# Final layer norm of the later FFN pieces: standard deviation on the scalar engine, reciprocal, shift and one tile per piece on the vector engine

A Trainium2 kernel in raw Bass, reviewed for correctness before it was run.

## The reference

~~~python
import numpy as np
import jax
import jax.numpy as jnp
def _softmax(x, axis=-1):
    return jax.nn.softmax(x, axis=axis)
def _gelu(x):
    return jax.nn.gelu(x, approximate=True)
def _silu(x):
    return jax.nn.silu(x)
def _sigmoid(x):
    return jax.nn.sigmoid(x)
def _layernorm(x, axis=-1, eps=1e-05):
    m = jnp.mean(x, axis=axis, keepdims=True)
    v = jnp.var(x, axis=axis, keepdims=True)
    return (x - m) / jnp.sqrt(v + eps)
def _scatter_add(tgt, idx, src, axis=0):
    return tgt.at[idx].add(src)
def _segment_sum(src, seg, n):
    return jax.ops.segment_sum(src, seg, n)
kernel_name = 'mk_seq_postln_d1_jaxref_r8_7f47a7'
def setup_inputs(seed: int=0):
    np.random.seed(seed)
    _w = jnp.asarray
    def _L0_attn_setup():
        import jax, jax.numpy as jnp
        import numpy as np
        import math
        D_MODEL, HEADS, KQ = (128, 16, 64)
        B, S = (4, 256)
        key = jax.random.key(seed)
        k0, k1, k2, k3, k4 = jax.random.split(key, 5)
        scale = D_MODEL ** (-0.5)
        return {'x_BSE': jax.random.normal(k0, (B, S, D_MODEL), dtype=jnp.float32), 'w_q': jax.random.normal(k1, (D_MODEL, HEADS, KQ), dtype=jnp.float32) * scale, 'w_k': jax.random.normal(k2, (D_MODEL, HEADS, KQ), dtype=jnp.float32) * scale, 'w_v': jax.random.normal(k3, (D_MODEL, HEADS, KQ), dtype=jnp.float32) * scale, 'w_o': jax.random.normal(k4, (D_MODEL, HEADS, KQ), dtype=jnp.float32) * scale}
    _L0_attn_in = _L0_attn_setup()
    def _L0_ffn_setup():
        import jax, jax.numpy as jnp
        import numpy as np
        D_MODEL = 128
        EXPANSION = 4
        D_HIDDEN = D_MODEL * EXPANSION
        NUM_STAGES = int(np.log2(D_HIDDEN))
        def butterfly(y, weights, dim):
            lead = y.shape[:-1]
            for stage in range(weights.shape[0]):
                s = 2 ** stage
                nb = dim // (2 * s)
                yr = y.reshape(*lead, nb, 2, s)
                a = yr[..., 0, :]
                b = yr[..., 1, :]
                w = weights[stage].reshape(nb, s, 2, 2)
                na = w[..., 0, 0] * a + w[..., 0, 1] * b
                nb2 = w[..., 1, 0] * a + w[..., 1, 1] * b
                y = jnp.stack([na, nb2], axis=-2).reshape(*lead, dim)
            return y
        key = jax.random.key(seed)
        ks = jax.random.split(key, 6)
        B, S = (4, 256)
        x = jax.random.normal(ks[0], (B, S, D_MODEL), jnp.float32)
        W_exp = jax.random.normal(ks[1], (D_MODEL, D_HIDDEN), jnp.float32) * 0.02
        b_exp = jnp.zeros((D_HIDDEN,), jnp.float32)
        up_weights = jax.random.normal(ks[2], (NUM_STAGES, D_HIDDEN // 2, 2, 2), jnp.float32) * 0.02
        up_bias = jnp.zeros((D_HIDDEN,), jnp.float32)
        down_weights = jax.random.normal(ks[3], (NUM_STAGES, D_HIDDEN // 2, 2, 2), jnp.float32) * 0.02
        W_con = jax.random.normal(ks[4], (D_HIDDEN, D_MODEL), jnp.float32) * 0.02
        b_con = jnp.zeros((D_MODEL,), jnp.float32)
        down_bias = jnp.zeros((D_MODEL,), jnp.float32)
        return dict(x=x, W_exp=W_exp, b_exp=b_exp, up_weights=up_weights, up_bias=up_bias, down_weights=down_weights, W_con=W_con, b_con=b_con, down_bias=down_bias)
    _L0_ffn_in = _L0_ffn_setup()
    _d = {'L0_attn_x_BSE': _L0_attn_in['x_BSE'], 'L0_attn_w_q': _L0_attn_in['w_q'], 'L0_attn_w_k': _L0_attn_in['w_k'], 'L0_attn_w_v': _L0_attn_in['w_v'], 'L0_attn_w_o': _L0_attn_in['w_o'], 'L0_ffn_W_exp': _L0_ffn_in['W_exp'], 'L0_ffn_b_exp': _L0_ffn_in['b_exp'], 'L0_ffn_up_weights': _L0_ffn_in['up_weights'], 'L0_ffn_up_bias': _L0_ffn_in['up_bias'], 'L0_ffn_down_weights': _L0_ffn_in['down_weights'], 'L0_ffn_W_con': _L0_ffn_in['W_con'], 'L0_ffn_b_con': _L0_ffn_in['b_con'], 'L0_ffn_down_bias': _L0_ffn_in['down_bias']}
    _x0 = _d['L0_attn_x_BSE']
    _d['L0_attn_x_BSE'] = jax.random.normal(jax.random.fold_in(jax.random.key(seed), 1), (4, 1024, 128), dtype=_x0.dtype)
    del _x0
    return _d
def reference(L0_attn_x_BSE, L0_attn_w_q, L0_attn_w_k, L0_attn_w_v, L0_attn_w_o, L0_ffn_W_exp, L0_ffn_b_exp, L0_ffn_up_weights, L0_ffn_up_bias, L0_ffn_down_weights, L0_ffn_W_con, L0_ffn_b_con, L0_ffn_down_bias):
    def _L0_attn_ref(x_BSE, w_q, w_k, w_v, w_o):
        import jax, jax.numpy as jnp
        import numpy as np
        import math
        D_MODEL, HEADS, KQ = (128, 16, 64)
        B, S = (4, 256)
        q_BSHK = jnp.einsum('BSE,EHK->BSHK', x_BSE, w_q)
        k_BMHK = jnp.einsum('BSE,EHK->BSHK', x_BSE, w_k)
        v_BMHK = jnp.einsum('BSE,EHK->BSHK', x_BSE, w_v)
        Kq = q_BSHK.shape[-1]
        logits_BSHM = jnp.einsum('BSHK,BMHK->BSHM', q_BSHK, k_BMHK) / math.sqrt(Kq)
        Sdim = logits_BSHM.shape[1]
        qpos = jnp.arange(Sdim)[:, None]
        mpos = jnp.arange(Sdim)[None, :]
        mask = jnp.where(qpos >= mpos, 0.0, -jnp.inf)[None, :, None, :]
        probs_BSHM = jax.nn.softmax(logits_BSHM + mask, axis=3)
        out_BSHK = jnp.einsum('BSHM,BMHK->BSHK', probs_BSHM, v_BMHK)
        return jnp.einsum('BSHK,EHK->BSE', out_BSHK, w_o)
    def _L0_ffn_ref(x, W_exp, b_exp, up_weights, up_bias, down_weights, W_con, b_con, down_bias):
        import jax, jax.numpy as jnp
        import numpy as np
        D_MODEL = 128
        EXPANSION = 4
        D_HIDDEN = D_MODEL * EXPANSION
        NUM_STAGES = int(np.log2(D_HIDDEN))
        def butterfly(y, weights, dim):
            lead = y.shape[:-1]
            for stage in range(weights.shape[0]):
                s = 2 ** stage
                nb = dim // (2 * s)
                yr = y.reshape(*lead, nb, 2, s)
                a = yr[..., 0, :]
                b = yr[..., 1, :]
                w = weights[stage].reshape(nb, s, 2, 2)
                na = w[..., 0, 0] * a + w[..., 0, 1] * b
                nb2 = w[..., 1, 0] * a + w[..., 1, 1] * b
                y = jnp.stack([na, nb2], axis=-2).reshape(*lead, dim)
            return y
        h = jnp.einsum('bsd,dh->bsh', x, W_exp) + b_exp
        h = butterfly(h, up_weights, D_HIDDEN)
        h = jax.nn.gelu(h + up_bias, approximate=False)
        h = butterfly(h, down_weights, D_HIDDEN)
        y = jnp.einsum('bsh,hd->bsd', h, W_con) + b_con
        return y + down_bias
    x = L0_attn_x_BSE
    x = _layernorm(x + _L0_attn_ref(x, L0_attn_w_q, L0_attn_w_k, L0_attn_w_v, L0_attn_w_o), axis=-1)
    x = _layernorm(x + _L0_ffn_ref(x, L0_ffn_W_exp, L0_ffn_b_exp, L0_ffn_up_weights, L0_ffn_up_bias, L0_ffn_down_weights, L0_ffn_W_con, L0_ffn_b_con, L0_ffn_down_bias), axis=-1)
    return x
_drawn_inputs = setup_inputs
def setup_inputs(seed=0):
    import zlib
    import numpy as np
    out = dict(_drawn_inputs(seed))
    spreads = {'L0_ffn_b_exp': (0.0, 0.1),
     'L0_ffn_up_bias': (0.0, 0.1),
     'L0_ffn_b_con': (0.0, 0.1),
     'L0_ffn_down_bias': (0.0, 0.1)}
    factors = {}
    for name, (base, spread) in spreads.items():
        noise = np.random.default_rng([zlib.crc32(name.encode()), seed]).standard_normal(out[name].shape)
        drawn = base * np.exp(spread * noise) if base else spread * noise
        out[name] = jnp.asarray(drawn.astype(out[name].dtype))
    for name, factor in factors.items():
        out[name] = (out[name] * factor).astype(out[name].dtype)
    return out
~~~

## The kernel before

This version passed the check below.

Parts that the change does not touch are left out, as marked.

~~~python
from contextlib import ExitStack
import concourse.bass as bass
from concourse import mybir
from concourse.alu_op_type import AluOpType as ALU
ACT = mybir.ActivationFunctionType
F32 = mybir.dt.float32
F32R = mybir.dt.float32r
AX_X = mybir.AxisListType.X
P = 128
B, S, D = 4, 1024, 128
H, K = 16, 64
PAIRS = H // 2
UNITS = B * PAIRS
TILES = S // P
CH = 512
CHUNKS = S // CH
TPC = CH // P
HID = 512
HT = HID // P
STAGES = 9
BLOCK_STAGES = 7
DOWN_LAG = 4
EPS = 1e-5
LOWEST = -3.0e38
STEPS = [(qc, kt) for qc in range(CHUNKS) for kt in range(TPC * (qc + 1))]
NS = len(STEPS)
START = [max(0, kt * P - qc * CH) for qc, kt in STEPS]
DIAG = [kt >= TPC * qc for qc, kt in STEPS]
ND = sum(DIAG)
SUMS = [(2 if START[s] else 1) if STEPS[s][1] == 1 else int(STEPS[s][1] > 1) for s in range(NS)]
NA = sum(SUMS)
PRING = 9
LAST_OF = [max(s for s in range(NS) if STEPS[s][0] == qc) for qc in range(CHUNKS)]
FIRST_OF = [min(s for s in range(NS) if STEPS[s][0] == qc) for qc in range(CHUNKS)]
# ... lines 35 to 40 left out
PV_AFTER = {1: [-5, -4, -3, -2, -1], 8: [0, 1, 2, 3], 9: [4, 5, 6]}
PV_LEFT = [s + NS for ss in PV_AFTER.values() for s in ss if s < 0]
assert sorted(s % NS for ss in PV_AFTER.values() for s in ss) == list(range(NS))
MAXES = [("max", ((h, 0, 0), (h, 1, 0))) for h in range(2)]
# ... lines 45 to 49 left out
BETWEEN, BEHIND, LATE = range(3)
FILL = [[[], [], []] for _ in range(NS)]
# ... lines 52 to 62 left out
COMPOSE_AFTER = [4, 5, 9]
RECIP_AFTER = 2
SCALE_AFTER = 6
OUT_AT = ((11, 1), (11, 2))
FILLERS = [(s, place, f) for s in range(NS) for place in range(3) for f in FILL[s][place]]
EARLY = ("proj", 0, 0)
LAST_PROJ = ("proj", 1, 1)
assert sum(f[0] == "max" for _, _, f in FILLERS) == len(MAXES)
STAGE_UNIT = [1 + 5 * n // 3 for n in range(2 * STAGES + 1)]
COMPOSE = {}
# ... lines 73 to 77 left out
NWORK, BLK = 4, 32
LAY_UNITS = TILES // 2
LAY_AT = (8, 2)
ONCE_AT = {("wo", 0): (1, 3, 2), ("wo", 1): (1, 6, 2), ("bias", 0): (0, 9, 2), ("con", 0): (0, 10, 2)}
EARLY_GROUPS = 2 * (B - 1)
LAST_NORM_AT = (1, 1)
LAST_RECIP, LAST_SCALE = 1, 3
FFN_PIECES = [(g * TPC, (g + 1) * TPC) for g in range(B * CHUNKS - 1)]
FFN_PIECES += [(B * TILES - TPC, B * TILES - 2), (B * TILES - 2, B * TILES)]
ACT_RESULTS = 3
X1_AT = {("x1", g): (UNITS - 1, g + 2 + 4 * (g > 2), 2) for g in range(EARLY_GROUPS)} | {("w2", 0): (UNITS - 1, 11, 2)}
NORMALISE_AT = {t: ((t // TILES + 1) * PAIRS + 3 + t % TILES, 10) for t in range((B - 2) * TILES)}
NORMALISE_AT |= {t: ((B - 1) * PAIRS + 3 + t % TILES // 2, 9 + t % 2) for t in range((B - 2) * TILES, (B - 1) * TILES)}
DEVIATION_AT = {(b + 1) * PAIRS + 2: b for b in range(B - 1)}
OUT_BACK = {0: 1, 1: 2}
# ... lines 93 to 114 left out
PREFETCH = [("proj", 0, 0), ("v", 0), ("proj", 1, 0), ("proj", 0, 1), ("v", 1), ("proj", 1, 1)] + MAXES + [("proj", 0, 0)]
SCHEDULE, NUMBER, n = [], {}, len(PREFETCH)
for u in range(UNITS):
    SCHEDULE.append([])
    for s, place, f in unit_fillers(u):
        SCHEDULE[u].append((s, place, f, n))
        NUMBER[u, f] = n
        n += 1
NUMBER |= {(-1 - (i == len(PREFETCH) - 1) * 0, f): i for i, f in enumerate(PREFETCH[:-1])}
NUMBER |= {(-2, EARLY): 0, (-1, EARLY): len(PREFETCH) - 1}
LAST_NORM, LAST_OUT = n, n + 1
def fillers_at(u, s, place):
    return [(f, n) for at, p, f, n in SCHEDULE[u] if (at, p) == (s, place)]
NSC = 2
assert 2 * NS % NSC == 0 and LAST_PROJ in PREFETCH
def butterfly_op(eng, y, sides, w, stage, rows, part):
# ... lines 131 to 133 left out
    terms = [w[:, :, :, :, i] if rows else w[:, :, :, i, :] for i in range(2)]
    if sides is None:
        sides = terms
    else:
# ... lines 138 to 140 left out
    src = pairs[:, :, :, part:part + 1].broadcast_to([y.shape[0], width // 2 // s, s, 2])
    return eng.tensor_tensor(sides[part], src, terms[part], ALU.mult)
def post_norm_layer(nc, x, w_q, w_k, w_v, w_o, W_exp, b_exp, up_w, up_b, down_w, W_con, b_con, down_b, out):
    ctx = ExitStack()
    with ctx:
        def sb(name, shape, dt=F32):
            return ctx.enter_context(nc.sbuf_tensor(name, shape, dt))
        def sem(name):
            return ctx.enter_context(nc.semaphore(name))
        X = sb("X", [P, B * TILES, D])
        XTH = sb("XTH", [P, 2 * S], F32R)
        XTL = sb("XTL", [P, 2 * S], F32R)
        WQKV = sb("WQKV", [P, 3, H * K])
        WOT = sb("WOT", [P, PAIRS, D])
        OT = sb("OT", [P, 3, CHUNKS, CH])
        QH = sb("QH", [P, 2, 2, S], F32R)
        QL = sb("QL", [P, 2, 2, S], F32R)
        KHL = sb("KHL", [P, 2, 2, S], F32R)
        KH1 = sb("KH1", [P, 2, 2, S], F32R)
        PR = sb("PR", [P, PRING, 2, CH])
        SUM = sb("SUM", [P, 3, 2, CH])
        VLO = sb("VLO", [P, 4, TPC, 2 * K])
        VHI = sb("VHI", [P, 2, TPC, 2 * K])
        WST = sb("WST", [P, 2, 2, P], F32R)
        WSV = sb("WSV", [P, 2, 2 * P], F32R)
        CMASK = sb("CMASK", [P, CH])
        IDN = sb("IDN", [P, P])
        ONES = sb("ONES", [P, K])
        R0 = sb("R0", [P, CH])
        R = sb("R", [P, CHUNKS, CH])
        RCOL = sb("RCOL", [P, 2, 4 * CH // P])
        RROW = nc.dram_tensor("RROW", [2, CHUNKS * CH], F32, kind="Internal").ap()
        MP = sb("MP", [P, 2 * TILES, 2])
        NEGM = sb("NEGM", [P, BLK])
        NROW = sb("NROW", [BLK, P])
        MV = sb("MV", [P, B * TILES, 2])
        BS = sb("BS", [P, TPC, 6])
        RSTD = sb("RSTD", [P, B * TILES])
        HALF = sb("HALF", [P, B * TILES])
        SHIFT = sb("SHIFT", [P, B * TILES])
        W1 = sb("W1", [P, HID])
        SW = sb("SW", [P, 2 * HID])
        W2 = sb("W2", [P, HT, D])
        BC = sb("BC", [P, D])
        BIAS1 = sb("BIAS1", [P, HT])
        ot_flat = OT[:, :, :, :].rearrange("p a q c -> p (a q c)")
        inner_w = [ot_flat[0:HT, st * 2 * P:(st + 1) * 2 * P] for st in range(BLOCK_STAGES)]
        BLOCKS = R[0:HT, 0, 0:P]
        w_raw = PR[:, :, :, :].rearrange("p a h c -> p (a h c)")
        wo_nat = ot_flat[:, BLOCK_STAGES * 2 * P:BLOCK_STAGES * 2 * P + PAIRS * P]
        wcon_nat = R[:, 1, :].rearrange("p (t d) -> p t d", t=HT)
        fly = SUM[:, :, :, :].rearrange("p a h c -> p (a h c)")
        block_scratch, row_scratch = fly[0:HT, 0:2 * P], fly[0:1, 0:2 * HID]
        outer_w = [fly[0:1, (1 + i) * 2 * CH:(2 + i) * 2 * CH] for i in range(STAGES - BLOCK_STAGES)]
        down_row = SW[:, 0:D]
        BROW = R0[0:1, :]
        w2t = W2[:, :, :].rearrange("p t d -> p (t d)")
        up_b_row = w2t[0:1, :]
        x1_hi_slots = [T[:, 0, h, c * CH:(c + 1) * CH] for T in (QH, QL) for h in range(2) for c in range(CHUNKS)]
# ... lines 200 to 203 left out
        G = [rows[:, i * HT * CH:(i + 1) * HT * CH].rearrange("p (t c) -> p t c", t=HT)
             for rows, i in [(w_raw, i) for i in range(DOWN_LAG)] + [(wqkv_flat, 0)]]
        SC = [ctx.enter_context(nc.psum_tensor(f"SC{i}", [P, CH], F32)) for i in range(NSC)]
        O = [ctx.enter_context(nc.psum_tensor(f"O{i}", [P, CH], F32)) for i in range(2)]
        WORK = [ctx.enter_context(nc.psum_tensor(f"WORK{i}", [P, CH], F32)) for i in range(NWORK)]
# ... lines 209 to 219 left out
        half_set, eps_added = sem("half_set"), sem("eps_added")
        brow_made, rstd_made, w2_made, w2_copied = sem("brow_made"), sem("rstd_made"), sem("w2_made"), sem("w2_copied")
        weights_hi, weights_lo = sem("weights_hi"), sem("weights_lo")
        v_weights_hi, v_weights_lo = sem("v_weights_hi"), sem("v_weights_lo")
        work_ready = sem("work_ready")
        work_free = [sem(f"work_free{i}") for i in range(NWORK)]
        qk_hi = sem("qk_hi")
        dup_landed = [sem("dup_landed0"), sem("dup_landed1")]
        sums_out, sums_landed, recip_made = sem("sums_out"), sem("sums_landed"), sem("recip_made")
        recip_landed, inverse_landed = sem("recip_landed"), sem("inverse_landed")
        negm_made, nrow_made, m_landed = sem("negm_made"), sem("nrow_made"), sem("m_landed")
        scores_ready, exp_done, mask_done = sem("scores_ready"), sem("exp_done"), sem("mask_done")
        pv_done, add_done, o_free = sem("pv_done"), sem("add_done"), sem("o_free")
        h1_added, stats_made = sem("h1_added"), sem("stats_made")
        x1_made, x1t_made, x1t_copied = sem("x1_made"), sem("x1t_made"), sem("x1t_copied")
        x1t_hi, w1_hi, w1_lo = sem("x1t_hi"), sem("w1_hi"), sem("w1_lo")
        hid_ready, gelu_done, y_ready, h2_made = sem("hid_ready"), sem("gelu_done"), sem("y_ready"), sem("h2_made")
        out_made, act_out_made, out_stored = sem("out_made"), sem("act_out_made"), sem("out_stored")
        shift_mult, shift_made = sem("shift_mult"), sem("shift_made")
        EXP_CREDIT, PV_CREDIT, ADD_CREDIT, O_CREDIT = NSC, PRING, PRING + 2, 2
        lay_banks = [SC[0][:, :], SC[1][:, :]]
        hid_banks = [SC[0][:, :], SC[1][:, :], WORK[(LAST_NORM - 1) % NWORK][:, :],
                     WORK[LAST_NORM % NWORK][:, :]]
        y_banks = [WORK[LAST_OUT % NWORK], WORK[(LAST_OUT + 1) % NWORK]]
        x_tiles = x.rearrange("b (t p) d -> p (b t) d", p=P)
        out_tiles = out.rearrange("b (t p) d -> p (b t) d", p=P)
        def y_bank(tile):
            return O[0] if tile >= FFN_PIECES[-1][0] else y_banks[tile // TPC % 2]
        def tokens_of(u):
            return u // PAIRS % 2 * S
        def v_units(u):
            return (u + 1, 4, 0) if u % 2 else (u, 2, TPC)
        def values(u, kt):
            return VLO[:, u % 4, kt, :] if kt < TPC else VHI[:, u % 2, kt - TPC, :]
        def keys_of(part, qt):
            lo = part * CH
            return lo, min(CH, (qt + 1) * P - lo)
        def ones_sums(unit, qc):
            return SUM[:, (unit * CHUNKS + qc) % 3, :, :]
        def attended(pair, qc):
            return OT[:, pair % 3, qc, :]
        def prob(unit, s, n=None):
            qc, kt = STEPS[s]
            n = CH - START[s] if n is None else n
            return PR[:, (unit * NS + s) % PRING, :, 0:n]
        block = ctx.enter_context(nc.Block())
        @block.sync
        def _(sp):
            sp.dma_start(X[:, 0:TPC, :], x_tiles[:, 0:TPC, :]).then_inc(in_x[0], 16)
            weights = [w.rearrange("e h k -> e (h k)") for w in (w_q, w_k, w_v)]
            first = [P, P, 2 * P]
            for n, w in enumerate(weights):
                sp.dma_start(WQKV[:, n, 0:first[n]], w[:, 0:first[n]]).then_inc(in_first, 16)
            sp.dma_start(X[:, TPC:TILES, :], x_tiles[:, TPC:TILES, :]).then_inc(in_x[1], 16)
            sp.dma_start(BLOCKS, b_exp.rearrange("(a n) -> a n", a=HT)).then_inc(in_b, 16)
            sp.dma_start(up_b_row, up_b.rearrange("(a n) -> a n", a=1)).then_inc(in_b, 16)
# ... lines 276 to 283 left out
            for st in range(STAGES):
# ... lines 285 to 287 left out
                else:
                    sp.dma_start(outer_w[st - BLOCK_STAGES], w).then_inc(in_rows, 16)
            for n, w in enumerate(weights):
                sp.dma_start(WQKV[:, n, first[n]:], w[:, first[n]:]).then_inc(in_w, 16)
            def copies(unit):
                par = unit % 2
# ... lines 294 to 304 left out
            def rows(unit):
                par = unit % 2
                sp.wait_ge(nrow_made, (unit + 1))
                dst = QL[K:K + 1, par, :, :].rearrange("a h (t c) -> a (h t) c", t=TILES)
                sp.dma_start(dst.bitcast(F32), NROW[0:2 * TILES, :].bitcast(F32)).then_inc(m_landed, 16)
            def inverses(unit):
                sp.wait_ge(sums_out, unit + 1)
# ... lines 312 to 327 left out
            sp.dma_start(W1[:, :], W_exp).then_inc(in_exp, 16)
            sp.dma_start(X[:, TILES:2 * TILES, :], x_tiles[:, TILES:2 * TILES, :]).then_inc(in_x[2], 16)
            rows(0)
            for u in range(UNITS):
                if u + 1 < UNITS:
                    copies(u + 1)
                if u < 2:
                    sp.dma_start(X[:, (u + 2) * TILES:(u + 3) * TILES, :],
                                 x_tiles[:, (u + 2) * TILES:(u + 3) * TILES, :]).then_inc(in_x[u + 3], 16)
                if u > 0:
                    inverses(u - 1)
                if u + 1 < UNITS:
                    rows(u + 1)
                for n in range(2 * STAGES):
                    if STAGE_UNIT[n] - 1 == u:
                        stage_weights(n)
            inverses(UNITS - 1)
            sp.wait_ge(m_landed, 16 * UNITS)
            for c in range(CHUNKS):
                sp.wait_ge(dup_landed[c], 64 * UNITS)
            for n, (first, end) in enumerate(FFN_PIECES):
                if n < ACT_RESULTS:
                    sp.wait_ge(out_made, end)
                else:
                    sp.wait_ge(act_out_made, end - FFN_PIECES[ACT_RESULTS][0])
                sp.dma_start(out_tiles[:, first:end, :], X[:, first:end, :]).then_inc(out_stored, 16)
            sp.wait_ge(out_stored, 16 * len(FFN_PIECES))
        @block.gpsimd
        def _(pool):
            nc.gpsimd.memset(IDN[:], 0.0).then_inc(pool_self, 1)
            nc.gpsimd.memset(CMASK[:], 0.0).then_inc(pool_self, 1)
            pool.wait_ge(pool_self, 1)
            nc.gpsimd.affine_select(out=IDN[:], in_=IDN[:], compare_op=ALU.not_equal, fill=1.0, base=0,
                                    pattern=[[-1, P]], channel_multiplier=1).then_inc(idn_set, 1)
            pool.wait_ge(pool_self, 2)
            nc.gpsimd.affine_select(out=CMASK[:, CH - P:], in_=CMASK[:, CH - P:], compare_op=ALU.is_ge, fill=LOWEST,
                                    base=0, pattern=[[-1, P]], channel_multiplier=1).then_inc(consts_set, 1)
            nc.gpsimd.memset(ONES[:], 1.0).then_inc(consts_set, 1)
            nc.gpsimd.memset(HALF[:], -0.5).then_inc(half_set, 1)
            pool.wait_ge(half_set, 1)
            nc.gpsimd.memset(KH1[K:P, :, :, :].bitcast(F32), 1.0).then_inc(ones_rows_set, 1)
            pool.wait_ge(ones_rows_set, 1)
            pool.sem_inc(add_done, ADD_CREDIT)
            pool_n = 2
            pool.wait_ge(in_b, 32)
            pool.wait_ge(in_rows, 16 * STAGES)
            for st in range(STAGES):
                y, scratch, w = (BLOCKS, block_scratch, inner_w[st]) if st < BLOCK_STAGES else \
                    (BROW, row_scratch, outer_w[st - BLOCK_STAGES])
                if st == BLOCK_STAGES:
                    pool.sem_inc(blocks_done, 1)
                    pool.wait_ge(brow_in, 16)
                for part in range(3):
                    butterfly_op(nc.gpsimd, y, scratch, w, st, True, part).then_inc(pool_self, 1)
                    pool_n += 1
                    if part > 0:
                        pool.wait_ge(pool_self, pool_n)
            nc.gpsimd.tensor_tensor(BROW[:, :], BROW[:, :], up_b_row, ALU.add).then_inc(brow_made, 1)
            fill = nc.gpsimd.to_reg(0.0)
            def mask(unit, s):
                if not DIAG[s]:
                    return
                pool.wait_ge(exp_done, (unit * (2 * NS) + (2 * s + 2 + EXP_CREDIT)))
                pool.sem_inc(pool_passed, 1)
                tri = prob(unit, s, P)
                nc.gpsimd.affine_select(out=tri, in_=tri, compare_op=ALU.is_ge, fill=fill, base=0,
                                        pattern=[[0, 2], [1, P]], channel_multiplier=-1).then_inc(mask_done, 1)
            def add(unit, s):
# ... lines 396 to 398 left out
                if DIAG[s]:
                    pool.wait_ge(mask_done, (unit * (ND) + diags_until(s + 1)))
                else:
                    pool.wait_ge(exp_done, (unit * (2 * NS) + (2 * s + 2 + EXP_CREDIT)))
                total = ones_sums(unit, qc)[:, :, START[s]:]
                if kt > 1:
                    pool.wait_ge(add_done, (unit * (NA) + (adds_until(s) + ADD_CREDIT)))
                    nc.gpsimd.tensor_tensor(total, total, prob(unit, s), ALU.add).then_inc(add_done, 1)
                    return
                if unit + qc > 1:
                    pool.wait_ge(sums_out, unit - 1 + qc)
                first = prob(unit, FIRST_OF[qc])
                if START[s]:
                    pool.sem_inc(pool_passed, 1)
                    nc.gpsimd.tensor_copy(ones_sums(unit, qc)[:, :, 0:START[s]], first[:, :, 0:START[s]]).then_inc(add_done, 1)
                nc.gpsimd.tensor_tensor(total, first[:, :, START[s]:], prob(unit, s), ALU.add).then_inc(add_done, 1)
            def compose(n):
                st, part = n // 3, n % 3
                if n == 0:
                    pool.wait_ge(in_exp, 16)
                if n == 3 * STAGES:
                    pool.wait_ge(con_copied, 1)
                if part == 0:
                    pool.wait_ge(stage_in, 16 * (st + 1))
                if n > 0 and part != 1:
                    pool.wait_ge(composed, n)
                y, stage = (W1[:, :], st) if st < STAGES else (w2t, 2 * STAGES - 1 - st)
                butterfly_op(nc.gpsimd, y, None, SW[:, :], stage, st < STAGES, part).then_inc(composed, 1)
            deviations = [0]
            def deviation(lo, hi):
                rs = RSTD[:, lo:hi]
                nc.gpsimd.tensor_scalar(rs, MV[:, lo:hi, 1], EPS, None, ALU.add).then_inc(eps_added, 1)
                deviations[0] += 1
                pool.wait_ge(eps_added, deviations[0])
                nc.gpsimd.tensor_tensor(rs, rs, HALF[:, 0:hi - lo], ALU.pow).then_inc(rstd_made, 1)
            for u in range(UNITS):
                if u in DEVIATION_AT:
                    b = DEVIATION_AT[u]
                    pool.wait_ge(stats_made, (b + 1) * TILES)
                    deviation(b * TILES, (b + 1) * TILES)
                for s in range(NS):
                    mask(u, s)
                    if s > 0:
                        add(u, s - 1)
                    for n in COMPOSE.get((u, s), []):
                        compose(n)
                add(u, NS - 1)
            pool.wait_ge(stats_made, B * TILES)
            deviation((B - 1) * TILES, B * TILES)
            for n, (first, end) in enumerate(FFN_PIECES):
                pool.wait_ge(x1_made, min(end, B * TILES))
                pool.wait_ge(stats_made, B * TILES + end)
                deviation(first, end)
                if n >= ACT_RESULTS:
                    pool.wait_ge(rstd_made, B + n + 1)
                    nc.gpsimd.tensor_tensor(SHIFT[:, first:end], MV[:, first:end, 0], RSTD[:, first:end],
                                            ALU.mult).then_inc(shift_mult, 1)
                    pool.wait_ge(shift_mult, n - ACT_RESULTS + 1)
                    nc.gpsimd.tensor_scalar(SHIFT[:, first:end], SHIFT[:, first:end], -1.0, None,
                                            ALU.mult).then_inc(shift_made, 1)
        @block.tensor
        def _(pe):
            def lay(n):
                pe.wait_ge(in_x[n], 16)
                for i in range(TPC):
                    t = nc.tensor.transpose(lay_banks[n][:, i * P:(i + 1) * P], X[:, n * TPC + i, :], IDN[:])
                t.then_inc(laid_made, 1)
            pe.wait_ge(idn_set, 1)
            for n in range(CHUNKS):
                lay(n)
            def take_work(at):
                if at >= NWORK:
                    pe.wait_ge(work_free[at % NWORK], at // NWORK)
                return WORK[at % NWORK]
            def evacuated(at):
                pe.wait_ge(work_free[at % NWORK], (at // NWORK + 1))
            def filler(u, f, at):
                w = take_work(at)
# ... lines 477 to 509 left out
                elif f[0] == "lay":
                    pe.wait_ge(in_x[f[1] + 1], 16)
                    for i in range(2):
                        t = nc.tensor.transpose(w[:, i * P:(i + 1) * P], X[:, f[1] * TILES + 2 * f[2] + i, :], IDN[:])
                elif f[0] == "out":
                    _, qc, last = f
# ... lines 516 to 545 left out
            def norm(w, unit):
                pe.wait_ge(add_done, (unit + 1) * NA + ADD_CREDIT)
                M = P // 4
# ... lines 549 to 655 left out
        def _(act):
# ... lines 657 to 665 left out
            def lay(n):
                act.wait_ge(laid_made, n + 1)
                hi(XTH[:, n * CH:(n + 1) * CH], lay_banks[n]).then_inc(xt_hi, 1)
            act.wait_ge(in_first, 48)
            stage_weights(0)
            lay(0)
            stage_v_weights(0)
            lay(1)
            def evacuate(u, f, at):
                w, free = WORK[at % NWORK], work_free[at % NWORK]
                if f[0] in ("max", "out", "w2", "wo", "con", "bias"):
                    return
                act.wait_ge(work_ready, at + 1)
                if f[0] == "x1":
                    hi(x1_hi_slots[f[1]], w[:, :]).then_inc(x1t_hi, 1)
                    return
                if f[0] == "proj":
# ... lines 683 to 685 left out
                    T = QH if n == 0 else KHL
                    hi(T[0:K, nxt, 0, cols], w[0:K, :])
                    hi(T[K:P, nxt, 1, cols], w[K:P, :]).then_inc(qk_hi, 1)
                elif f[0] == "v":
                    unit, slots, tile = v_units(u)
                    if f[1] == 0 and u > 0:
                        act.wait_ge(pv_done, (u - u % 2) * NS + PV_CREDIT)
                    V = VHI if tile else VLO
                    dst = V[:, unit % slots:unit % slots + 2, 2 * f[1]:2 * f[1] + 2, :].rearrange("p u t k -> p t u k")
# ... lines 695 to 698 left out
                else:
                    act.wait_ge(sums_landed, (u - 1) * 16 + 16)
                    nc.scalar.activation(R0[:, :], w[:, :], ACT.Copy).then_inc(sums_out, 1)
                    act.wait_ge(sums_out, u)
                    act.sem_inc(free, 1)
            def exp(unit, s, h):
                qc, kt = STEPS[s]
                n, use = CH - START[s], 2 * s + h
                act.wait_ge(scores_ready, (unit * (2 * NS) + (use + 1)))
                if h == 0:
                    before, back = (s - PRING, 0) if s >= PRING else (s - PRING + NS, -NA)
                    act.wait_ge(pv_done, (unit * (NS) + (s + 1 - PRING + PV_CREDIT)))
                    act.wait_ge(add_done, (unit * (NA) + (adds_reading(before) + back + ADD_CREDIT)))
                nc.scalar.activation(prob(unit, s)[:, h, :], SC[use % NSC][:, 0:n], ACT.Exp,
                                     scale=K ** -0.5).then_inc(exp_done, 1)
            def staged(u, f):
                if f == LAST_PROJ:
                    if u < 0:
                        act.wait_ge(in_w, 48)
                    stage_weights(u + 2)
                if f == ("v", 1) and u % 2 == 0 and u + 2 < UNITS:
                    stage_v_weights(u + 2)
            act.wait_ge(rows_set, 1)
            for n, f in enumerate(PREFETCH):
                evacuate(-2 if n == 0 else -1, f, n)
                staged(-1, f)
            for u in range(UNITS):
                for s in range(NS):
                    exp(u, s, 0)
                    if (u, s) == W1_SPLIT_AT:
                        act.wait_ge(composed, 3 * STAGES)
                        hi(W1H, W1[:, :]).then_inc(w1_hi, 1)
                    for place in range(3):
                        for f, n in fillers_at(u, s, place):
                            evacuate(u, f, n)
                            if f != LAST_PROJ or u + 2 < UNITS:
                                staged(u, f)
                        if place == BETWEEN:
                            exp(u, s, 1)
            evacuate(UNITS, ("norm", 1), LAST_NORM)
            for g in range(B * CHUNKS):
                for t_ in range(HT):
                    act.wait_ge(hid_ready, g * HT + t_ + 1)
                    if t_ == 0 and g > DOWN_LAG:
                        act.wait_ge(y_ready, g - DOWN_LAG)
                    nc.scalar.activation(G[g % (DOWN_LAG + 1)][:, t_, :], hid_banks[t_], ACT.Gelu,
                                         bias=BIAS1[:, t_:t_ + 1]).then_inc(gelu_done, 1)
                n = g - (EARLY_GROUPS - 2)
                if 0 <= n < B * CHUNKS - EARLY_GROUPS:
                    act.wait_ge(x1t_made, n + 1)
                    hi(x1_hi_slots[EARLY_GROUPS + n], O[(EARLY_GROUPS + n) % 2][:, :]).then_inc(x1t_hi, 1)
            for n in range(ACT_RESULTS, len(FFN_PIECES)):
                act.wait_ge(shift_made, n - ACT_RESULTS + 1)
                for t in range(*FFN_PIECES[n]):
                    nc.scalar.activation(X[:, t, :], X[:, t, :], ACT.Identity, scale=RSTD[:, t:t + 1],
                                         bias=SHIFT[:, t:t + 1]).then_inc(act_out_made, 1)
        @block.vector
        def _(dve):
            links = [0]
            def link(op):
                links[0] += 1
                op.then_inc(dve_self, 1)
                dve.wait_ge(dve_self, links[0])
            def lo(dst, src, hi_part):
                return nc.vector.tensor_tensor(dst, src, hi_part.bitcast(F32), ALU.subtract)
            nc.vector.memset(QL[K:P, :, :, :].bitcast(F32), 0.0)
            nc.vector.memset(NEGM[:], 0.0)
            nc.vector.memset(MP[:], LOWEST).then_inc(rows_set, 1)
            def lay(n):
                dve.wait_ge(xt_hi, n + 1)
                lo(XTL[:, n * CH:(n + 1) * CH], lay_banks[n], XTH[:, n * CH:(n + 1) * CH]).then_inc(laid_copied, 1)
            def stage_low(unit):
# ... lines 771 to 783 left out
            def consume(u, f, at):
# ... lines 785 to 801 left out
                elif f[0] == "max":
# ... lines 803 to 805 left out
                    for h, qt, part in pieces:
                        _, n = keys_of(part, qt)
                        cell = MP[:, h * TILES + qt, part:part + 1]
                        cols = w[:, at_col:at_col + n]
                        at_col += n
                        if (part + 1) * TPC > qt:
                            op = nc.vector.tensor_tensor_reduce(cols, cols, CMASK[:, CH - n:], 1.0, LOWEST,
                                                                ALU.add, ALU.max, cell)
                        else:
                            op = nc.vector.tensor_reduce(cell, cols, AX_X, ALU.max)
                    op.then_inc(free, 1)
                    if f == MAXES[-1]:
                        dve.wait_ge(free, at // NWORK + 1)
                        nc.vector.tensor_reduce(NEGM[:, 0:2 * TILES], MP[:, :, :], AX_X, ALU.max,
                                                negate=True).then_inc(negm_made, 1)
                        dve.wait_ge(negm_made, u + 2)
                        if u >= 0:
                            dve.wait_ge(m_landed, (u + 1) * 16)
                        for b in range(0, P, BLK):
                            op = nc.vector.transpose(NROW[:, b:b + BLK], NEGM[b:b + BLK, :])
                        op.then_inc(nrow_made, 1)
                elif f[0] == "lay":
# ... lines 828 to 830 left out
                elif f[0] == "out":
# ... lines 832 to 834 left out
                    xs = X[:, first:first + TPC, :]
                    nc.vector.tensor_tensor(xs, w[:, :].rearrange("p (t d) -> p t d", t=TPC), xs, ALU.add).then_inc(free, 1)
                    if last % PAIRS < PAIRS - 1:
                        return
                    dve.wait_ge(free, at // NWORK + 1)
                    for t in range(first, first + TPC):
                        nc.vector.bn_stats(BS[:, t - first, :], X[:, t, :]).then_inc(h1_added, 1)
                    dve.wait_ge(h1_added, first + TPC)
                    for t in range(first, first + TPC):
                        nc.vector.bn_aggr(MV[:, t, :], BS[:, t - first, :]).then_inc(stats_made, 1)
                elif f[0] == "x1":
                    g = f[1]
# ... lines 847 to 855 left out
                elif f[0] == "con":
                    dve.wait_ge(work_ready, at + 1)
                    nc.vector.tensor_copy(w2t, w[:, :]).then_inc(con_copied, 1)
                    dve.wait_ge(con_copied, 1)
                    dve.sem_inc(free, 1)
                elif f[0] == "bias":
                    dve.wait_ge(in_bc, 32)
                    nc.vector.tensor_tensor(BC[:, :], BC[:, :], down_row, ALU.add).then_inc(bc_made, 1)
                    dve.wait_ge(work_ready, at + 1)
                    nc.vector.tensor_copy(BIAS1[:, :], w[:, 0:HT]).then_inc(free, 1)
                    dve.wait_ge(bc_made, 1)
                elif f[0] == "w2":
                    dve.wait_ge(work_ready, at + 1)
                    nc.vector.tensor_copy(w2t, w[:, :]).then_inc(free, 1)
            def add_bc(g):
                xs = X[:, g * TPC:(g + 1) * TPC, :]
                bc = BC[:, :].rearrange("p (a d) -> p a d", a=1).broadcast_to([P, TPC, D])
                link(nc.vector.tensor_tensor(xs, xs, bc, ALU.add))
            def normalise_tile(t, done):
                nc.vector.tensor_scalar(X[:, t, :], X[:, t, :], MV[:, t, 0:1], RSTD[:, t:t + 1],
                                        ALU.subtract, ALU.mult).then_inc(done, 1)
            def normalise(g, done):
                for t in range(g * TPC, (g + 1) * TPC):
                    normalise_tile(t, done)
            def recip(unit):
                dve.wait_ge(sums_landed, unit * 16 + 32)
                nc.vector.reciprocal(RCOL[:, 1, :], RCOL[:, 0, :]).then_inc(recip_made, 1)
            def scale(unit):
                dve.wait_ge(inverse_landed, unit * 32 + 32)
                for qc in range(CHUNKS):
                    nc.vector.tensor_tensor(attended(unit, qc), O[qc][:, :], R[:, qc, :], ALU.mult).then_inc(o_free, 1)
            def window(u):
                for s in range(NS):
# ... lines 889 to 904 left out
                    for t, when in NORMALISE_AT.items():
                        if when == (u, s):
                            dve.wait_ge(rstd_made, t // TILES + 1)
                            normalise_tile(t, x1_made)
            dve.wait_ge(consts_set, 1)
            for n, f in enumerate(PREFETCH):
                if f[0] != "v":
                    consume(-2 if n == 0 else -1, f, n)
# ... lines 913 to 922 left out
            for qc in range(CHUNKS):
                consume(UNITS + qc, ("out", qc, UNITS - 1), LAST_OUT + qc)
            def residual(n):
                first, end = FFN_PIECES[n]
                at = first % TPC * P
                dve.wait_ge(y_ready, n + 1)
                xs = X[:, first:end, :]
                y = y_bank(first)[:, at:at + (end - first) * P].rearrange("p (t d) -> p t d", t=end - first)
                nc.vector.tensor_tensor(xs, y, xs, ALU.add).then_inc(h2_made, 1)
                dve.wait_ge(h2_made, n + 1)
                for t in range(first, end):
                    nc.vector.bn_stats(BS[:, t % TPC, :], X[:, t, :]).then_inc(h1_added, 1)
                dve.wait_ge(h1_added, B * TILES + end)
                for t in range(first, end):
                    nc.vector.bn_aggr(MV[:, t, :], BS[:, t % TPC, :]).then_inc(stats_made, 1)
            def result(n):
                dve.wait_ge(rstd_made, B + n + 1)
                normalise(n, out_made)
            dve.wait_ge(rstd_made, B)
            for g in range(EARLY_GROUPS, B * CHUNKS):
                normalise(g, x1_made)
            for n in range(len(FFN_PIECES)):
                residual(n)
                if 0 < n <= ACT_RESULTS:
                    result(n - 1)
                if n + EARLY_GROUPS < B * CHUNKS:
                    copy_x1t(n + EARLY_GROUPS)
_INS = ["L0_attn_x_BSE", "L0_attn_w_q", "L0_attn_w_k", "L0_attn_w_v", "L0_attn_w_o", "L0_ffn_W_exp", "L0_ffn_b_exp",
        "L0_ffn_up_weights", "L0_ffn_up_bias", "L0_ffn_down_weights", "L0_ffn_W_con", "L0_ffn_b_con",
        "L0_ffn_down_bias"]
_OUTS = [((B, S, D), "float32")]
def kernel(**inputs):
    import numpy as _np
    import concourse.bacc as _bacc
    from concourse import mybir as _mybir
    from concourse.bass_utils import run_bass_kernel_spmd as _run
    nc = _bacc.Bacc("TRN2", target_bir_lowering=False, num_devices=1)
    arrays, args = {}, []
    for name in _INS:
        a = _np.ascontiguousarray(inputs[name])
        arrays[f"in_{name}_dram"] = a
        args.append(nc.dram_tensor(f"in_{name}_dram", a.shape, _mybir.dt.from_np(a.dtype), kind="ExternalInput").ap())
    for i, (shape, dtype) in enumerate(_OUTS):
        dt = _mybir.dt.from_np(_np.dtype(dtype))
        args.append(nc.dram_tensor(f"out_{i}_dram", shape, dt, kind="ExternalOutput").ap())
# ... lines 968 to 972 left out
~~~

## The change

The tail of the kernel computes the second layer norm piece by piece. For pieces 3 to 8 the change takes the power, the shift product and the negation away from the Pool engine. The scalar engine now computes sqrt(var + eps) with a preloaded table. The vector engine takes the reciprocal, forms -mean*rstd in one instruction and normalises the last tile of each piece, while the scalar engine normalises the others. The store queue waits on both engines' counters, so the closing chain becomes shorter and its work is shared.

~~~diff
--- before.py
+++ after.py
@@ -177,8 +177,9 @@
         BS = sb("BS", [P, TPC, 6])
         RSTD = sb("RSTD", [P, B * TILES])
         HALF = sb("HALF", [P, B * TILES])
         SHIFT = sb("SHIFT", [P, B * TILES])
+        EPSC = sb("EPSC", [P, 1])
         W1 = sb("W1", [P, HID])
         SW = sb("SW", [P, 2 * HID])
         W2 = sb("W2", [P, HT, D])
         BC = sb("BC", [P, D])
@@ -234,9 +235,9 @@
         x1_made, x1t_made, x1t_copied = sem("x1_made"), sem("x1t_made"), sem("x1t_copied")
         x1t_hi, w1_hi, w1_lo = sem("x1t_hi"), sem("w1_hi"), sem("w1_lo")
         hid_ready, gelu_done, y_ready, h2_made = sem("hid_ready"), sem("gelu_done"), sem("y_ready"), sem("h2_made")
         out_made, act_out_made, out_stored = sem("out_made"), sem("act_out_made"), sem("out_stored")
-        shift_mult, shift_made = sem("shift_mult"), sem("shift_made")
+        eps_set, std_made, shift_made = sem("eps_set"), sem("std_made"), sem("shift_made")
         EXP_CREDIT, PV_CREDIT, ADD_CREDIT, O_CREDIT = NSC, PRING, PRING + 2, 2
         lay_banks = [SC[0][:, :], SC[1][:, :]]
         hid_banks = [SC[0][:, :], SC[1][:, :], WORK[(LAST_NORM - 1) % NWORK][:, :],
                      WORK[LAST_NORM % NWORK][:, :]]
@@ -348,9 +349,10 @@
             for n, (first, end) in enumerate(FFN_PIECES):
                 if n < ACT_RESULTS:
                     sp.wait_ge(out_made, end)
                 else:
-                    sp.wait_ge(act_out_made, end - FFN_PIECES[ACT_RESULTS][0])
+                    sp.wait_ge(act_out_made, end - FFN_PIECES[ACT_RESULTS][0] - (n - ACT_RESULTS + 1))
+                    sp.wait_ge(out_made, ACT_RESULTS * TPC + n - ACT_RESULTS + 1)
                 sp.dma_start(out_tiles[:, first:end, :], X[:, first:end, :]).then_inc(out_stored, 16)
             sp.wait_ge(out_stored, 16 * len(FFN_PIECES))
         @block.gpsimd
         def _(pool):
@@ -363,8 +365,9 @@
             nc.gpsimd.affine_select(out=CMASK[:, CH - P:], in_=CMASK[:, CH - P:], compare_op=ALU.is_ge, fill=LOWEST,
                                     base=0, pattern=[[-1, P]], channel_multiplier=1).then_inc(consts_set, 1)
             nc.gpsimd.memset(ONES[:], 1.0).then_inc(consts_set, 1)
             nc.gpsimd.memset(HALF[:], -0.5).then_inc(half_set, 1)
+            nc.gpsimd.memset(EPSC[:], EPS).then_inc(eps_set, 1)
             pool.wait_ge(half_set, 1)
             nc.gpsimd.memset(KH1[K:P, :, :, :].bitcast(F32), 1.0).then_inc(ones_rows_set, 1)
             pool.wait_ge(ones_rows_set, 1)
             pool.sem_inc(add_done, ADD_CREDIT)
@@ -444,19 +447,12 @@
                         compose(n)
                 add(u, NS - 1)
             pool.wait_ge(stats_made, B * TILES)
             deviation((B - 1) * TILES, B * TILES)
-            for n, (first, end) in enumerate(FFN_PIECES):
+            for first, end in FFN_PIECES[:ACT_RESULTS]:
                 pool.wait_ge(x1_made, min(end, B * TILES))
                 pool.wait_ge(stats_made, B * TILES + end)
                 deviation(first, end)
-                if n >= ACT_RESULTS:
-                    pool.wait_ge(rstd_made, B + n + 1)
-                    nc.gpsimd.tensor_tensor(SHIFT[:, first:end], MV[:, first:end, 0], RSTD[:, first:end],
-                                            ALU.mult).then_inc(shift_mult, 1)
-                    pool.wait_ge(shift_mult, n - ACT_RESULTS + 1)
-                    nc.gpsimd.tensor_scalar(SHIFT[:, first:end], SHIFT[:, first:end], -1.0, None,
-                                            ALU.mult).then_inc(shift_made, 1)
         @block.tensor
         def _(pe):
             def lay(n):
                 pe.wait_ge(in_x[n], 16)
@@ -746,11 +742,17 @@
                 n = g - (EARLY_GROUPS - 2)
                 if 0 <= n < B * CHUNKS - EARLY_GROUPS:
                     act.wait_ge(x1t_made, n + 1)
                     hi(x1_hi_slots[EARLY_GROUPS + n], O[(EARLY_GROUPS + n) % 2][:, :]).then_inc(x1t_hi, 1)
+            nc.scalar.preload_act_table_set("sqrt_and_others")
+            act.wait_ge(eps_set, 1)
             for n in range(ACT_RESULTS, len(FFN_PIECES)):
+                first, end = FFN_PIECES[n]
+                act.wait_ge(stats_made, B * TILES + end)
+                nc.scalar.activation(RSTD[:, first:end], MV[:, first:end, 1], ACT.Sqrt,
+                                     bias=EPSC[:, 0:1]).then_inc(std_made, 1)
                 act.wait_ge(shift_made, n - ACT_RESULTS + 1)
-                for t in range(*FFN_PIECES[n]):
+                for t in range(first, end - 1):
                     nc.scalar.activation(X[:, t, :], X[:, t, :], ACT.Identity, scale=RSTD[:, t:t + 1],
                                          bias=SHIFT[:, t:t + 1]).then_inc(act_out_made, 1)
         @block.vector
         def _(dve):
@@ -937,13 +939,23 @@
                     nc.vector.bn_aggr(MV[:, t, :], BS[:, t % TPC, :]).then_inc(stats_made, 1)
             def result(n):
                 dve.wait_ge(rstd_made, B + n + 1)
                 normalise(n, out_made)
+            def shared_result(n):
+                first, end = FFN_PIECES[n]
+                dve.wait_ge(std_made, n - ACT_RESULTS + 1)
+                nc.vector.reciprocal(RSTD[:, first:end], RSTD[:, first:end]).then_inc(rstd_made, 1)
+                dve.wait_ge(rstd_made, B + n + 1)
+                nc.vector.scalar_tensor_tensor(SHIFT[:, first:end], MV[:, first:end, 0], -1.0,
+                                               RSTD[:, first:end], ALU.mult, ALU.mult).then_inc(shift_made, 1)
+                normalise_tile(end - 1, out_made)
             dve.wait_ge(rstd_made, B)
             for g in range(EARLY_GROUPS, B * CHUNKS):
                 normalise(g, x1_made)
             for n in range(len(FFN_PIECES)):
                 residual(n)
+                if n >= ACT_RESULTS:
+                    shared_result(n)
                 if 0 < n <= ACT_RESULTS:
                     result(n - 1)
                 if n + EARLY_GROUPS < B * CHUNKS:
                     copy_x1t(n + EARLY_GROUPS)
~~~

## The check

The check is the build for the chip, then a run in the instruction-level simulator with its race detector on. The run must end, and the outputs must be finite and agree with the reference within bounds. The ways it can end:

A. it passes
B. a data race: two accesses to the same memory (SBUF, PSUM or DRAM) that nothing orders, a PSUM bank conflict among them
C. a semaphore race: a wait that different increments can meet, or an increment or clear that is not ordered with a wait and can change what the wait sees
D. deadlock or hang: instructions wait on each other for ever, whether the build finds the cycle, the simulator stops, or the run times out
E. NaN or inf turns up in an output or on the way
F. wrong values: finite, but they differ from the reference by more than the check allows
G. a read of memory that was never written or still holds another tile's data, or an access out of bounds
H. the build refuses the kernel: no space, an operand or instruction that the hardware rules do not allow, or a check of the builder such as low-precision accumulation
I. the chip stops the program with an error

## The review, before the run

**Layout.** FFN_PIECES has nine entries: seven of four tiles, (0,4) to (24,28), then (28,30) and (30,32). ACT_RESULTS is 3. Pieces 0 to 2 are normalised by `result` on the vector engine, and pieces 3 to 8 are now shared.

**Least trusted: `out_made`, now raised by two kinds of work.** Before the change only `result(0..2)` raised it, four per piece in tile order, so `sp.wait_ge(out_made, end)` meant exactly "tiles below `end` are done".

`shared_result` now ends with `normalise_tile(end - 1, out_made)`. In the vector loop it stands before `result(n - 1)`:

- n=1: `result(0)` takes the count to 4.
- n=2: `result(1)` takes it to 8.
- n=3: `shared_result(3)` runs first and tile 15 takes it to 9. Then `result(2)` handles tiles 8, 9, 10 and 11, giving 10, 11, 12 and 13.

For piece 2 the sync engine waits for `out_made` >= 12. That value is reached when tile 10 finishes. Tile 11's `tensor_scalar`, which rewrites X[:, 11, :] in place, is the 13th increment.

The DMA of X[:, 8:12, :] therefore starts with nothing ordering its read of tile 11 after that write. No other wait on the sync queue covers it, because the wait for 13 belongs to piece 3 and comes after this DMA is issued. In time the write probably lands before the DMA reads, so values may look right. A detector that goes by ordering still reports it. Calling `result(n - 1)` before `shared_result(n)` would restore the meaning of 12.

**Later store waits.** Piece 3 needs `act_out_made` >= 16-12-1 = 3 (tiles 12 to 14) and `out_made` >= 13. Piece 7 needs 13 (12+1) and 17. Piece 8 needs 14 and 18. The totals are 14 and 18, so these are right.

**`rstd_made`, raised by Pool and the vector engine.** Pool gives 4 for the batches and 3 for pieces 0 to 2. The vector engine's first reciprocal is not ordered after Pool's seventh increment. The next vector wait is for B+3+1 = 8, which needs all eight increments. The wait for 7 in `result(2)` comes after it. A strict detector might dislike the two sources, but no wait can be met too early. Existing waits such as `in_first` >= 48 likewise need every one of several unordered increments.

**RSTD, MV and SHIFT.** The scalar engine's Sqrt waits for `stats_made` >= 32+end, so MV is complete. The old reads of RSTD by the x1 normalisation precede it: `residual(n)` waits on `y_ready`, which depends on x1. The reciprocal waits on `std_made`. `scalar_tensor_tensor` and `normalise_tile` wait on `rstd_made` after the in-place write, which covers the same-engine read-after-write that the Trainium skill's VectorE page warns of. The scalar engine reads RSTD and SHIFT only after `shift_made`. Each SHIFT column is written once.

**X.** The scalar engine takes `range(first, end - 1)` and the vector engine takes `end - 1`, so the tiles are disjoint. Both follow `h2_made`.

**Deadlock.** The vector engine blocks in `shared_result(3)` until the scalar engine has finished all GELU groups. Group 7 needs `y_ready` >= 3, which the earlier residuals allow. Both late `copy_x1t` calls are at n=0 and n=1. No cycle appears in the shown code.

**Build and space.** The declared tiles come to about 211.8 KB, against about 212,800 usable bytes per partition, so EPSC's four bytes fit. `eps_set` is raised once and waited on. One unproven call is `preload_act_table_set("sqrt_and_others")`.

**Numerics.** (mean * -1) * rstd is the right shift, and Identity with scale and bias then gives (x-mean)*rstd. The skill's ScalarE page measured Sqrt at a maximum of 58 ULP on [1,2), which is ample here.

Chances: A 7%, B 73%, C 10%, D 2%, E 1%, F 2%, G 1%, H 4%, I 0%.

Forecast: B.

## The result

The version failed with a data race.

~~~text
RaceCondition: Serialization hazard (Pool instruction with Q7 core 4 writing SBUF partitions 64-79 then Pool instruction with Q7 core 0 writing SBUF partitions 64-79): the earlier instruction is Pool instruction #12 and engine Pool is only synchronized with Pool instructions through #11 when the current instruction issues; two Q7 cores both reading, or both writing, the same 16 SBUF partitions at the same time can corrupt data and hang the Pool engine (seen on trn2 hardware). Make the Pool engine wait for the earlier instruction's completion before it issues the current one.
Earlier instruction:
I-864 :  PL Memset out=[dt.float32@EPSC_set:[[1, 128], [1, 1]]] mode=Const constant=925353388  update:S[eps_set]++1
Current instruction:
I-866 :  PL Memset wait:S[half_set]>=1 out=[dt.float32@KH1_set+262144:[[4096, 64], [1, 4096]]] mode=Const constant=1065353216  update:S[ones_rows_set]++1
~~~

## The repair

A later version passed the same check. Against the failing version:

~~~diff
--- before.py
+++ after.py
@@ -360,19 +360,18 @@
             nc.gpsimd.memset(CMASK[:], 0.0).then_inc(pool_self, 1)
             pool.wait_ge(pool_self, 1)
             nc.gpsimd.affine_select(out=IDN[:], in_=IDN[:], compare_op=ALU.not_equal, fill=1.0, base=0,
                                     pattern=[[-1, P]], channel_multiplier=1).then_inc(idn_set, 1)
             pool.wait_ge(pool_self, 2)
             nc.gpsimd.affine_select(out=CMASK[:, CH - P:], in_=CMASK[:, CH - P:], compare_op=ALU.is_ge, fill=LOWEST,
                                     base=0, pattern=[[-1, P]], channel_multiplier=1).then_inc(consts_set, 1)
             nc.gpsimd.memset(ONES[:], 1.0).then_inc(consts_set, 1)
             nc.gpsimd.memset(HALF[:], -0.5).then_inc(half_set, 1)
-            nc.gpsimd.memset(EPSC[:], EPS).then_inc(eps_set, 1)
             pool.wait_ge(half_set, 1)
             nc.gpsimd.memset(KH1[K:P, :, :, :].bitcast(F32), 1.0).then_inc(ones_rows_set, 1)
             pool.wait_ge(ones_rows_set, 1)
             pool.sem_inc(add_done, ADD_CREDIT)
             pool_n = 2
             pool.wait_ge(in_b, 32)
             pool.wait_ge(in_rows, 16 * STAGES)
             for st in range(STAGES):
                 y, scratch, w = (BLOCKS, block_scratch, inner_w[st]) if st < BLOCK_STAGES else \
@@ -759,18 +758,19 @@
             links = [0]
             def link(op):
                 links[0] += 1
                 op.then_inc(dve_self, 1)
                 dve.wait_ge(dve_self, links[0])
             def lo(dst, src, hi_part):
                 return nc.vector.tensor_tensor(dst, src, hi_part.bitcast(F32), ALU.subtract)
             nc.vector.memset(QL[K:P, :, :, :].bitcast(F32), 0.0)
             nc.vector.memset(NEGM[:], 0.0)
+            nc.vector.memset(EPSC[:], EPS).then_inc(eps_set, 1)
             nc.vector.memset(MP[:], LOWEST).then_inc(rows_set, 1)
             def lay(n):
                 dve.wait_ge(xt_hi, n + 1)
                 lo(XTL[:, n * CH:(n + 1) * CH], lay_banks[n], XTH[:, n * CH:(n + 1) * CH]).then_inc(laid_copied, 1)
             def stage_low(unit):
                 col = unit % PAIRS * P
                 dve.wait_ge(weights_hi, unit + 1)
                 lo(WST[:, 1, :, :], WQKV[:, 0:2, col:col + P], WST[:, 0, :, :]).then_inc(weights_lo, 1)
             def stage_v_low(unit):
@@ -947,22 +947,22 @@
                 dve.wait_ge(rstd_made, B + n + 1)
                 nc.vector.scalar_tensor_tensor(SHIFT[:, first:end], MV[:, first:end, 0], -1.0,
                                                RSTD[:, first:end], ALU.mult, ALU.mult).then_inc(shift_made, 1)
                 normalise_tile(end - 1, out_made)
             dve.wait_ge(rstd_made, B)
             for g in range(EARLY_GROUPS, B * CHUNKS):
                 normalise(g, x1_made)
             for n in range(len(FFN_PIECES)):
                 residual(n)
+                if 0 < n <= ACT_RESULTS:
+                    result(n - 1)
                 if n >= ACT_RESULTS:
                     shared_result(n)
-                if 0 < n <= ACT_RESULTS:
-                    result(n - 1)
                 if n + EARLY_GROUPS < B * CHUNKS:
                     copy_x1t(n + EARLY_GROUPS)
 _INS = ["L0_attn_x_BSE", "L0_attn_w_q", "L0_attn_w_k", "L0_attn_w_v", "L0_attn_w_o", "L0_ffn_W_exp", "L0_ffn_b_exp",
         "L0_ffn_up_weights", "L0_ffn_up_bias", "L0_ffn_down_weights", "L0_ffn_W_con", "L0_ffn_b_con",
         "L0_ffn_down_bias"]
 _OUTS = [((B, S, D), "float32")]
 def kernel(**inputs):
     import numpy as _np
     import concourse.bacc as _bacc
~~~

## Which parts matter

Each of these was run through the same check:

- only the part of the repair at lines 369 to 369 (from `nc.gpsimd.memset(EPSC[:], EPS).then_inc(eps_set, 1)`) of the failing version: deadlocked ("DeadlockException: Deadlock detected! / simulate(): machine quiescent with 52 timeline(s) still parked — deadlock: /   core 0 I-13179: parked on SemWait { wait: SyncWait { sync_type: semaphore, id: 177, ant_name: Some("eps_set"), wait_mode: sem_ge_imm, wait_value: Some(1), wait_reg: None }, receive_overhead_ns: 4 }")
- only the part of the repair at lines 768 to 768 (from `nc.vector.memset(MP[:], LOWEST).then_inc(rows_set, 1)`) of the failing version: failed with a data race ("RaceCondition: Single-core race (core 0) / WRITE(EPSC) without proper synchronization with prior op WRITE(EPSC) which is DVE instruction #3, but this WRITE is only synchronized with DVE instructions through #0. / Prior Instruction I-13216 : DVE Memset out=[dt.float32@EPSC_set:[[1, 128], [1, 1]]] mode=Const constant=925353388  update:S[eps_set]++1")
- only the part of the repair at lines 956 to 959 (from `if n >= ACT_RESULTS:`) of the failing version: failed with a data race, as before
- the repair without its part at lines 369 to 369 (from `nc.gpsimd.memset(EPSC[:], EPS).then_inc(eps_set, 1)`) of the failing version: failed with a data race ("RaceCondition: Single-core race (core 0) / WRITE(EPSC) without proper synchronization with prior op WRITE(EPSC) which is DVE instruction #3, but this WRITE is only synchronized with DVE instructions through #0. / Prior Instruction I-13216 : DVE Memset out=[dt.float32@EPSC_set:[[1, 128], [1, 1]]] mode=Const constant=925353388  update:S[eps_set]++1")
- the repair without its part at lines 768 to 768 (from `nc.vector.memset(MP[:], LOWEST).then_inc(rows_set, 1)`) of the failing version: deadlocked ("DeadlockException: Deadlock detected! / simulate(): machine quiescent with 52 timeline(s) still parked — deadlock: /   core 0 I-13179: parked on SemWait { wait: SyncWait { sync_type: semaphore, id: 177, ant_name: Some("eps_set"), wait_mode: sem_ge_imm, wait_value: Some(1), wait_reg: None }, receive_overhead_ns: 4 }")
- the repair without its part at lines 956 to 959 (from `if n >= ACT_RESULTS:`) of the failing version: failed with a data race ("RaceCondition: Single-core race (core 0) / READ(X) without proper synchronization with prior op WRITE(X) which is DVE instruction #2060, but this READ is only synchronized with DVE instructions through #2059. The current op is SDMA packets on HWDGE queue of SP (qSPDynamicHW) engines 0,1,2,3,4,5,6,7,8,9,10,11,12,13,14,15 (#464 on engine 0). / Prior Instruction I-15913 : DVE TensorScalarPtr out=[dt.float32@X_set+1408:[[4096, 128], [1, 128]]] in=[dt.float32@X_set+1408:[[4096, 128], [1, 128]], dt.float32@MV_set+22:[[64, 128], [1, 1]], dt.float32@RSTD_set+11:")

## Why

Two faults were introduced, both unordered accesses. The tool stopped at the first; the review named only the second.

**First fault, on Pool.** The setup code now reads, in order:

- `nc.gpsimd.memset(HALF[:], -0.5).then_inc(half_set, 1)`
- `nc.gpsimd.memset(EPSC[:], EPS).then_inc(eps_set, 1)`
- `pool.wait_ge(half_set, 1)`
- the memset of `KH1[K:P, :, :, :]`

Before the change HALF's memset was the last Pool instruction before that wait, so the wait covered every Pool instruction ahead of KH1's memset. EPSC's memset now stands between them and raises a different semaphore, for which Pool does not wait. The message says so: the earlier instruction is #12, EPSC's memset, and Pool is synchronized "through #11".

The two memsets touch different tensors. They meet in partitions. EPSC covers all 128, and the message assigns 64-79 to core 4. KH1's memset covers 64 partitions from K = 64, and the message assigns 64-79 to core 0. Two cores may then write the same 16 partitions at once.

**Second fault, on the vector engine.** In the failing order, trip n=3 runs `shared_result(3)` before `result(2)`. After `result(0)` and `result(1)`, `out_made` stands at 8. Tile 15 makes it 9, and tiles 8, 9, 10 and 11 make it 10, 11, 12 and 13. The sync engine's wait for piece 2 is `out_made` >= 12, so its DMA does not wait for tile 11.

The repair without lines 956 to 959 shows this race. The unordered write is at `X_set+1408`, and 1408 / 128 = 11; its RSTD operand is at offset 11 as well.

**The repair.** Three parts, all needed:

- Removing EPSC's memset from Pool (line 369) makes HALF's memset again the last one before the wait. Alone, it takes away the only increment of `eps_set`. The scalar engine then reaches `act.wait_ge(eps_set, 1)`, which nothing can satisfy, and the run deadlocks. No other instruction holds it in a cycle; the increment is simply missing.
- Adding the memset to the vector engine (line 768) supplies that increment. Alone, EPSC has two unordered writers, and the tool reports a write race on EPSC against DVE instruction #3.
- Putting `result(n - 1)` before `shared_result(n)` makes tiles 8 to 11 the counts 9 to 12 and tile 15 the count 13. Alone, it leaves the Pool race as before.

These are cures and not silencing. Pool no longer has an uncovered instruction ahead of KH1's memset, and 12 again means that all four tiles of piece 2 are written. The rest of the change stays in the passing version untouched: the Sqrt, the reciprocal, the combined shift, the two-source `rstd_made` and the altered store counts.

Keeping EPSC on Pool but placing its memset before HALF's should also satisfy the first check, since ONES's memset stands there in the version that passed. Not run. The evidence does not say how Pool divides a memset that starts at partition 64, beyond what the message states.

## On a chip

The tool message says that two Q7 cores writing the same 16 partitions at the same time can corrupt data and hang the Pool engine, "seen on trn2 hardware", and the Trainium skill's GPSIMD Engine Reference states that consecutive Pool instructions are no barrier between the cores, so the first fault could do harm. The second could store tile 11 before it is normalised; that rests on the code's missing order, and no run shows the DMA actually winning.

## The review in hindsight

The letter was right, and the `out_made` race was real: the count "giving 10, 11, 12 and 13" and the named tile 11 fit the later run, which names tile 11's write and shows the DMA synchronized only through the instruction before it. It was not the first failure, though, and the review missed the one that came first.

The step that fell short is "`eps_set` is raised once and waited on." That is true, but it counts the increment against the scalar engine's wait and stops there. The new memset was never checked against the next instruction on its own engine, as if Pool's program order were enough. The review's other mention of EPSC only asks whether its four bytes fit.

The code held a hint. `pool.wait_ge(half_set, 1)` stands between HALF's memset and a memset of KH1, which does not touch HALF. A wait with no data reason on the same engine is there to order Pool against itself. The change put an instruction with another semaphore inside that pair, and KH1's memset starts at partition 64 while EPSC's covers all 128.

The doubt about two sources for `rstd_made` is not settled by the passing version: it keeps both, but there `result(2)` waits for 7 before the first vector reciprocal, so the unordered increments that the review described are gone. The run without lines 956 to 959 kept the old order and stopped at the race on X, with no semaphore race reported.

## What to carry to other kernels

When an instruction is inserted between a producer and the wait on its semaphore, ask what that wait was covering: a new instruction that raises something else falls outside it. When a second kind of work raises a counter that is waited for by value, list the increments in program order and see which write each awaited value now stands for. After finding one race, go on through the rest of the change, since here each of two races failed the check without the other.
